# A change to a kernel

A Trainium2 kernel in raw Bass for eight cores. Each change is traced through the code before it is run; then its result is given, and at the end why.

## The inputs

The reference program's inputs, by name, type and shape, before any split over the cores:

~~~text
L0_attn_hidden_states: float32 [2, 512, 512]
L0_attn_w_qa: float32 [512, 192]
L0_attn_g_qa: float32 [192]
L0_attn_w_qb: float32 [192, 6144]
L0_attn_w_kva: float32 [512, 128]
L0_attn_g_kva: float32 [64]
L0_attn_w_kvb: float32 [64, 8192]
L0_attn_w_o: float32 [4096, 512]
L0_ffn_lora_A: float32 [8, 16, 512]
L0_ffn_lora_B: float32 [8, 512, 16]
L0_ffn_W: float32 [512, 512]
L0_ffn_bias: float32 [512]
L0_ffn_lora_weights: float32 [8]
L0_c: float32 [2, 512]
L0_wmod: float32 [512, 3072]
~~~

## The kernel

This version passes the check below. Parts that the changes do not touch are left out, as marked.

~~~python
from contextlib import ExitStack
import numpy as np
import concourse.bass as bass
from concourse import mybir
CORES = 8
B, S, H = 2, 512, 512
NH = 32
QR, KVR, RD, ND, VD = 192, 64, 64, 128, 128
P = 128
KT = S // P
HC = H // P
QRB = QR - P
LAT = QR + KVR + RD
WQ_COLS = QR + KVR
GH = 4
G = NH // GH
SECTIONS = 6
SCALING = (ND + RD) ** -0.5
EPS_LN, EPS_RMS = 1e-5, 1e-6
SHIFT_A, SCALE_A, GATE_A, SHIFT_B, SCALE_B, GATE_B = range(SECTIONS)
WARM_UP = 16
KEEP_WARM = 3
KEEP_WARM_EARLY = 4
KEEP_WARM_LATE = 5
PIECES = (slice(0, H // 2), slice(H // 2, 3 * H // 4), slice(3 * H // 4, H))
T_LAG = 3
WO_LAG = 7
O_LAG = 10
PROBS = 6
RAW_WQ = 3
WO_RING = 6
W_RING = 4
EARLY_ABSORB = 4
ABSORBED_IN = {3: 4, 5: 5, 11: 6, 15: 7}
GATE_A_AT, GATE_B_AT = 6, 19
GATE_STEPS = (7, 10, 14), (20, 22, 27)
SUM_AT = {GATE_A: 0, SHIFT_B: 1, GATE_B: 2, SCALE_B: 0}
SUMMED_IN = {GATE_A: (-2, -1, 0, 0), SHIFT_B: (10, 11, 11, 12), GATE_B: (15, 15, 18, 18), SCALE_B: (23, 26, 30, 31)}
def build(nc, x, c_col, w_lat, g_lat_q, g_lat_k, wq_pack, rope_pack, wv_pack, wo_pack, w_mod,
          lora_a, lora_b, lora_w, w_ffn, bias, ident_in, rope_q, rope_k, out):
    fp32 = mybir.dt.float32
    f32r = mybir.dt.float32r
    ALU = mybir.AluOpType
    ACT = mybir.ActivationFunctionType
    AX_X = mybir.AxisListType.X
    ctx = ExitStack()
    with ctx:
        def sb(name, shape, dt=fp32, where=ctx):
            return where.enter_context(nc.sbuf_tensor(name, shape, dt))
        def sem(name):
            return ctx.enter_context(nc.semaphore(name))
        ident = sb("ident", [P, P])
        x_own = sb("x_own", [P, H])
        ropeq = sb("ropeq", [P, 2, RD])
        ropek = sb("ropek", [P, 2, KT, RD])
        gq = sb("gq", [P, 2])
        gk = sb("gk", [P, KVR])
        bias_b = sb("bias_b", [P, H])
        c_in = sb("c_in", [P, HC])
        e_col = sb("e_col", [P, HC])
        s_col = sb("s_col", [P, HC])
        ones = sb("ones", [P, P])
        mod_col = sb("mod_col", [P, 4, HC])
        stats = sb("stats", [P, KT, 6])
        mv = sb("mv", [P, KT, 2])
# ... lines 66 to 71 left out
        mod_sum = sb("mod_sum", [P, 3, H])
        gates = sb("gates", [P, 2, H])
        kt_hi = sb("kt_hi", [P, S], f32r)
        kt_lo = sb("kt_lo", [P, S], f32r)
# ... lines 76 to 119 left out
        lora_b_sb = sb("lora_b_sb", [P, H])
        lora_w_sb = sb("lora_w_sb", [P, 1])
        w_ffn_sb = sb("w_ffn_sb", [P, HC, H])
        lora_h = sb("lora_h", [P, P])
        late = ExitStack()
        x2 = sb("x2", [P, H], where=late)
# ... lines 126 to 130 left out
        ps = [ctx.enter_context(nc.psum_tensor(f"ps{i}", [P, S], fp32)) for i in range(8)]
        s_bank, t_bank, pv_bank, q_bank, v_bank, o_bank = ps[0:2], ps[2:4], ps[4], ps[5], ps[6], ps[7]
        turn_bank, q_lat_bank, mod_bank = ps[0:4], ps[4], ps[5]
        kv_bank, kt_bank = (ps[6], ps[2]), ps[0:2]
        ld_c, ld_ident, ld_lat_q, ld_lat_k, ld_rope, ld_gain, ld_bias, ld_lora, ld_ffn, stored = (
            sem(n) for n in ("ld_c", "ld_ident", "ld_lat_q", "ld_lat_k", "ld_rope", "ld_gain", "ld_bias", "ld_lora", "ld_ffn",
                             "stored"))
        ld_x = [sem(f"ld_x{t}") for t in range(KT)]
        ld_mod = [[sem(f"ld_mod{s}_{k}") for k in range(HC)] for s in range(SECTIONS)]
        ld_wq, ld_rw, ld_wvo = ([sem(f"{n}{g}") for g in range(G)] for n in ("ld_wq", "ld_rw", "ld_wvo"))
        dve_step, pool_step = sem("dve_step"), sem("pool_step")
        ones_ready, e_ready, silu_ready, shift_ready, var_ready, sd_ready, xn_act, xn_dve, turned, mod_done, mod_ready = (
            sem(n) for n in ("ones_ready", "e_ready", "silu_ready", "shift_ready", "var_ready", "sd_ready", "xn_act", "xn_dve",
                             "turned", "mod_done", "mod_ready"))
        own_modulated, rest_act, rest_dve = (sem(n) for n in ("own_modulated", "rest_act", "rest_dve"))
        q_lat_done, kv_done, q_squared, k_squared, q_nrm, k_nrm, q_tok_ready, kp_ready, kc_ready = (
            sem(n) for n in ("q_lat_done", "kv_done", "q_squared", "k_squared", "q_nrm", "k_nrm",
                             "q_tok_ready", "kp_ready", "kc_ready"))
        scale_act, scale_added = sem("scale_act"), sem("scale_added")
        scale_summed, k_rope_copied, k_roped = (sem(n) for n in ("scale_summed", "k_rope_copied", "k_roped"))
        q_lat_turned, k_turned, qlat_hi, qlat_lo, kt_hi_ready, kt_lo_ready = (
            sem(n) for n in ("q_lat_turned", "k_turned", "qlat_hi", "qlat_lo", "kt_hi_ready", "kt_lo_ready"))
        absorbed, w_hi_ready, w_lo_ready, rope_hi_ready, rope_lo_ready = (
            sem(n) for n in ("absorbed", "w_hi_ready", "w_lo_ready", "rope_hi_ready", "rope_lo_ready"))
        q_done, q_copied, q_roped, qt_done, q_hi_ready, q_lo_ready = (
            sem(n) for n in ("q_done", "q_copied", "q_roped", "qt_done", "q_hi_ready", "q_lo_ready"))
        s_done, max_ready, exp_done, rec_ready, normed, normed_dve, t_done, t_hi_ready, t_lo_ready = (
            sem(n) for n in ("s_done", "max_ready", "exp_done", "rec_ready", "normed", "normed_dve", "t_done", "t_hi_ready",
                             "t_lo_ready"))
        pv_done, x_ready, v_done, v_hi_ready, v_lo_ready, wo_hi_ready, wo_lo_ready, o_done = (
            sem(n) for n in ("pv_done", "x_ready", "v_done", "v_hi_ready", "v_lo_ready", "wo_hi_ready", "wo_lo_ready",
                             "o_done"))
        chunk_summed = sem("chunk_summed")
        mod2_ready = sem("mod2_ready")
        o_half, w_ffn_gated = sem("o_half"), sem("w_ffn_gated")
        wo_lo_dve, gate_size = sem("wo_lo_dve"), sem("gate_size")
        pv_half, mod_summed, mod_used, extra_copied, gate_abs, gate_ready, lora_b_ready = (
            sem(n) for n in ("pv_half", "mod_summed", "mod_used", "extra_copied", "gate_abs", "gate_ready",
                             "lora_b_ready"))
        x2_ready, var2_ready, sd2_ready, xn2_ready, turned2, h2_act, h2_dve, lora_done, lora_ready, xb_ready = (
            sem(n) for n in ("x2_ready", "var2_ready", "sd2_ready", "xn2_ready", "turned2", "h2_act", "h2_dve",
                             "lora_done", "lora_ready", "xb_ready"))
        ffn_done, y_ready = sem("ffn_done"), sem("y_ready")
        block = ctx.enter_context(nc.Block())
        def slots():
            return range(NH)
        def tokens(t):
            return x_own[:, :] if t == 0 else x_rest[:, t - 1, :]
        def group_in(g):
            return g if 0 <= g < G else None
        def absorb_bank(g):
            return (o_bank, t_bank[1], o_bank, v_bank)[g] if g < EARLY_ABSORB else v_bank
        def key_half(k):
            tiles = slice(2 * k, 2 * k + 2)
            return tiles, slice(2 * k * P, 2 * (k + 1) * P), kv_bank[k][:, 0:2 * P].rearrange("p (t d) -> p t d", d=P)
        def copied_before(i):
            return 2 if GATE_B_AT < i else 0
        def on_vector(i):
            return i >= WO_LAG and i % GH == GH - 1
        def split_on_vector(m):
            return m in (NH - 5, NH - 3, NH - 1)
        def wo_split_by(m):
            before = sum(split_on_vector(n) for n in range(m + 1))
            return (wo_lo_dve, before) if split_on_vector(m) else (wo_lo_ready, m + 1 - before)
        def ffn_bank(k):
            return (t_bank[1], pv_bank, v_bank)[k][:, 0:PIECES[k].stop - PIECES[k].start]
        def queries_by(g):
            return g + 2 if g >= 0 else 0
        def query_part(g, half):
            heads = slice(2 * half, 2 * half + 2) if g == 0 else slice(0, GH)
            return (half + 1 if g == 0 else queries_by(g), heads, slice(heads.start * P, heads.stop * P),
                    q_lat_bank if g == 0 and half else q_bank)
        def values_of(g):
            return v_hi[:, g % 2, :], v_lo[:, g % 2, :]
        def normed_by(i):
            before = sum(on_vector(n) for n in range(i + 1))
            return (normed_dve, before) if on_vector(i) else (normed, i + 1 - before)
        def wait_count(eng, semaphore, count):
            if count > 0:
                eng.wait_ge(semaphore, count)
        @block.sync
        def _(sp):
            def load_wq(g):
                if g >= RAW_WQ:
                    sp.wait_ge(absorbed, g - RAW_WQ + 1)
                    sp.wait_ge(rope_lo_ready, 2 * (g - RAW_WQ + 1))
                sp.dma_start(wq_in[:, g % RAW_WQ], wq_pack[g]).then_inc(ld_wq[g], 16)
                sp.dma_start(rope_in[:, g % RAW_WQ], rope_pack[g]).then_inc(ld_rw[g], 16)
            def load_wo(g):
                if g >= 2:
                    sp.wait_ge(v_done, g - 1)
                    sp.wait_ge(wo_lo_ready, GH * (g - 1))
                sp.dma_start(wv_in[:, g % 2], wv_pack[g]).then_inc(ld_wvo[g], 16)
                sp.dma_start(wo_in[:, g % 2], wo_pack[g]).then_inc(ld_wvo[g], 16)
            def load_mod(section, sections_before):
                wait_count(sp, mod_summed, sections_before)
                for k in range(HC):
                    sp.dma_start(wm[:, k, :], w_mod[section, :, k, :]).then_inc(ld_mod[section][k], 16)
            sp.dma_start(c_in[:, :], c_col).then_inc(ld_c, 16)
            sp.dma_start(x_own[:, :], x[0:P, :]).then_inc(ld_x[0], 16)
            sp.dma_start(ident[:, :], ident_in).then_inc(ld_ident, 16)
            for place, section in enumerate((SCALE_A, SHIFT_A)):
                for k in range(HC):
                    sp.dma_start(wm_a[:, place, k, :], w_mod[section, :, k, :]).then_inc(ld_mod[section][k], 16)
            for t in range(1, KT):
                sp.dma_start(x_rest[:, t - 1, :], x[t * P:(t + 1) * P, :]).then_inc(ld_x[t], 16)
            sp.dma_start(w_l[:, :, 0:QR], w_lat[:, :, 0:QR]).then_inc(ld_lat_q, 16)
            sp.dma_start(w_l[:, :, QR:LAT], w_lat[:, :, QR:LAT]).then_inc(ld_lat_k, 16)
            load_wq(0)
            sp.dma_start(gq[:, :], g_lat_q).then_inc(ld_gain, 16)
            sp.dma_start(gk[:, :], g_lat_k.partition_broadcast(P)).then_inc(ld_gain, 16)
            sp.dma_start(ropek[:, :, :, :], rope_k).then_inc(ld_rope, 16)
            sp.dma_start(ropeq[:, :, :], rope_q).then_inc(ld_rope, 16)
            load_mod(GATE_A, 0)
            for g in range(1, RAW_WQ):
                load_wq(g)
            load_wq(3)
            load_wo(0)
            load_wq(4)
            load_wo(1)
            for g in range(5, G):
                load_wq(g)
            for g in range(2, G):
                if g <= 4:
                    load_mod((SHIFT_B, GATE_B, SCALE_B)[g - 2], g + 1)
                load_wo(g)
                if g == 5:
                    sp.dma_start(bias_b[:, :], bias.partition_broadcast(P)).then_inc(ld_bias, 16)
                    sp.dma_start(lora_a_sb[:, :, :], lora_a).then_inc(ld_lora, 16)
                    sp.dma_start(lora_b_sb[:, :], lora_b).then_inc(ld_lora, 16)
                    sp.dma_start(lora_w_sb[:, :], lora_w).then_inc(ld_lora, 16)
                    sp.dma_start(w_ffn_sb[:, :, :], w_ffn).then_inc(ld_ffn, 16)
            for k, cols in enumerate(PIECES):
                sp.wait_ge(y_ready, k + 1)
                sp.dma_start(out[:, cols], y[:, cols]).then_inc(stored, 16)
            sp.wait_ge(stored, 16 * len(PIECES))
        @block.tensor
        def _(pe):
            mm = nc.tensor.matmul
            turn = nc.tensor.transpose
            def mod_columns(bank, col, place):
                for n in range(HC):
                    last = mm(bank[:, col + n:col + n + 1], mod_sum[:, place, n * P:(n + 1) * P], ones[:, 0:1],
                              start=True, stop=True)
                return last
            def mod_rows(bank, place):
                return mm(bank[:, :], ones[:, :], mod_sum[:, place, :], start=True, stop=True)
            def absorb(g):
                pe.wait_ge(ld_wq[g], 16)
                bank = absorb_bank(g)
                for h in range(GH):
                    w_k = wq_in[:, g % RAW_WQ, h, QR:WQ_COLS]
                    mm(bank[:, h * P:h * P + KVR], wq_in[:, g % RAW_WQ, h, 0:P], w_k, start=True, stop=True)
                    last = mm(bank[0:QRB, h * P + KVR:(h + 1) * P], wq_in[:, g % RAW_WQ, h, P:QR], w_k,
                              start=True, stop=True)
                last.then_inc(absorbed, 1)
            def query(g, half=0):
# ... lines 288 to 295 left out
                else:
                    pe.wait_ge(q_lo_ready, queries_by(g - 1))
                hi_a = wh[:, g % W_RING, 0, heads].rearrange("p h d -> p (h d)")
                lo_a = wl[:, g % W_RING, heads].rearrange("p h d -> p (h d)")
# ... lines 300 to 306 left out
            def turn_query(g, half=0):
                count, heads, _, bank = query_part(g, half)
                pe.wait_ge(q_roped, count)
                for h in range(heads.start, heads.stop):
                    last = turn(bank[:, h * P:(h + 1) * P], qs[:, h, :], ident[:, :])
                last.then_inc(qt_done, 1)
            def keep_warm(count, bank=o_bank):
                for _ in range(count):
                    mm(bank[:, 0:P], ones[:, :], ones[:, :], start=True, stop=True)
            def key_latents(t):
                for c in range(HC):
                    last = mm(kv_bank[t // 2][:, t % 2 * P:(t % 2 + 1) * P], h_t[:, c, t * P:(t + 1) * P], w_l[:, c, QR:LAT],
                              start=(c == 0), stop=(c == HC - 1))
                if t % 2:
                    last.then_inc(kv_done, 1)
            def turn_keys(k):
                pe.wait_ge(kp_ready, k + 1)
                pe.wait_ge(k_roped, k + 1)
                for t in range(2):
                    last = turn(kt_bank[k][:, t * P:(t + 1) * P], kp[:, 2 * k + t, :], ident[:, :])
                last.then_inc(k_turned, 1)
# ... lines 328 to 330 left out
            def turn_tokens(t):
                pe.wait_ge(xn_act if t < 2 else xn_dve, t + 1 if t < 2 else t - 1)
                for c in range(HC):
                    last = turn(turn_bank[c][:, t * P:(t + 1) * P], xn[:, t, c * P:(c + 1) * P], ident[:, :])
                last.then_inc(turned, 1)
# ... lines 336 to 346 left out
            keep_warm(KEEP_WARM)
            pe.wait_ge(mod_summed, 2)
            mod_columns(mod_bank, HC, 1).then_inc(mod_done, 1)
            keep_warm(KEEP_WARM)
            pe.wait_ge(ld_lat_q, 16)
# ... lines 352 to 375 left out
            def scores(i):
# ... lines 377 to 379 left out
                if new_queries:
                    pe.wait_ge(q_hi_ready, count)
                if i == 0:
                    pe.wait_ge(kt_lo_ready, 1)
# ... lines 384 to 387 left out
                if new_queries:
                    pe.wait_ge(q_lo_ready, count)
                mm(bank[:, :], q_lo[:, g % 2, cols], kt_hi[:, :], start=False, stop=False)
                if i == 0:
                    pe.wait_ge(kt_lo_ready, 2)
                mm(bank[:, :], q_hi[:, g % 2, cols], kt_lo[:, :], start=False, stop=True).then_inc(s_done, 1)
            def turn_probs(i):
                pe.wait_ge(*normed_by(i))
                if i == 1:
                    pe.wait_ge(w_lo_ready, 2 * 2)
                wait_count(pe, t_lo_ready, i - 1)
                for j in range(KT):
                    last = turn(t_bank[i % 2][:, j * P:(j + 1) * P], probs[:, i % PROBS, j * P:(j + 1) * P], ident[:, :])
                last.then_inc(t_done, 1)
            def weigh_latents(g, part):
                if part is pt_hi:
                    pe.wait_ge(t_hi_ready, GH * (g + 1))
                    if g == 0:
                        pe.wait_ge(kc_ready, 2)
                    wait_count(pe, x_ready, g)
                else:
                    pe.wait_ge(t_lo_ready, GH * (g + 1))
                for j in range(KT):
                    last = mm(pv_bank[:, :], kc[:, j, :], part[:, g % 2, j].rearrange("p h q -> p (h q)"),
                              start=(part is pt_hi and j == 0), stop=(part is pt_lo and j == KT - 1))
                last.then_inc(pv_half if part is pt_hi else pv_done, 1)
            def values(g):
                pe.wait_ge(ld_wvo[g], 32)
                pe.wait_ge(x_ready, g + 1)
                wait_count(pe, v_lo_ready, g)
                wait_count(pe, w_lo_ready, 2 * min(G, EARLY_ABSORB + g + 2))
                wait_count(pe, extra_copied, copied_before(GH * (g + 2) + 1))
                for h in range(GH):
                    cols = slice(h * P, (h + 1) * P)
                    last = mm(v_bank[:, cols], wv_in[:, g % 2, h, :], x_sb[:, cols], start=True, stop=True)
                last.then_inc(v_done, 1)
            def project(m):
                g, h = divmod(m, GH)
                if h == 0:
                    pe.wait_ge(v_hi_ready, g + 1)
                    pe.wait_ge(v_lo_ready, g + 1)
                if m == 0:
                    pe.wait_ge(extra_copied, 1)
                pe.wait_ge(*wo_split_by(m))
                cols, r = slice(h * P, (h + 1) * P), m % WO_RING
                hi, lo = values_of(g)
                mm(o_bank[:, :], lo[:, cols], wo_hi[:, r, :], start=(m == 0), stop=False)
                mm(o_bank[:, :], hi[:, cols], wo_lo[:, r, :], start=False, stop=False)
                mm(o_bank[:, :], hi[:, cols], wo_hi[:, r, :], start=False, stop=(m == NH - GH - 1)).then_inc(o_done, 1)
            def project_last_group():
                hi, lo = values_of(G - 1)
                pe.wait_ge(v_hi_ready, G)
                pe.wait_ge(v_lo_ready, G)
                for k in range(2):
                    pe.wait_ge(exp_done, NH)
                    half = slice(k * H // 2, (k + 1) * H // 2)
                    for h in range(GH):
                        m = NH - GH + h
                        pe.wait_ge(*wo_split_by(m))
                        cols, r = slice(h * P, (h + 1) * P), m % WO_RING
                        bank = s_bank[k][:, 0:H // 2]
                        mm(bank, lo[:, cols], wo_hi[:, r, half], start=(h == 0), stop=False)
                        mm(bank, hi[:, cols], wo_lo[:, r, half], start=False, stop=False)
                        last = mm(bank, hi[:, cols], wo_hi[:, r, half], start=False, stop=(h == GH - 1))
                    last.then_inc(o_half, 1)
            for i in slots():
                g, r = divmod(i, GH)
# ... lines 455 to 457 left out
                if i + 2 in (2, 3):
                    pe.wait_ge(w_lo_ready, 2 * (i + 1))
                    absorb(i + 2)
                if r == 0 and group_in(g + 1):
                    query(g + 1)
                if r == 1 and group_in(g - 2) is not None:
                    values(g - 2)
                if r < 2 and i >= O_LAG:
                    project(i - O_LAG)
                if r == 2 and group_in(g + 1):
                    turn_query(g + 1)
                if r == 2 and i >= O_LAG:
                    project(i - O_LAG)
                if r >= 2 and group_in(g - 1) is not None:
                    weigh_latents(g - 1, (pt_hi, pt_lo)[r - 2])
                if r == 3 and i >= O_LAG:
                    project(i - O_LAG)
                if i in ABSORBED_IN:
                    wait_count(pe, v_lo_ready, g - 1)
                    wait_count(pe, w_lo_ready, 2 * ABSORBED_IN[i])
                    absorb(ABSORBED_IN[i])
                if i == GATE_A_AT:
                    pe.wait_ge(mod_summed, 3)
                    mod_rows(o_bank, SUM_AT[GATE_A]).then_inc(mod_used, 1)
                if i == GATE_B_AT:
                    pe.wait_ge(v_lo_ready, g - 1)
                    pe.wait_ge(w_lo_ready, 2 * G)
                    pe.wait_ge(mod_summed, 5)
                    mod_rows(v_bank, SUM_AT[GATE_B]).then_inc(mod_used, 1)
            first_left = NH - O_LAG
            turn_probs(NH - 3)
            project(first_left)
            turn_probs(NH - 2)
            project(first_left + 1)
            turn_probs(NH - 1)
            values(G - 2)
            weigh_latents(G - 1, pt_hi)
            weigh_latents(G - 1, pt_lo)
            project(first_left + 2)
            values(G - 1)
            for m in range(first_left + 3, NH - GH):
                project(m)
            project_last_group()
            pe.wait_ge(v_lo_ready, G)
            pe.wait_ge(mod_summed, 6)
            mod_columns(v_bank, 0, SUM_AT[SCALE_B])
            mod_columns(v_bank, HC, SUM_AT[SHIFT_B]).then_inc(mod_used, 1)
            keep_warm(KEEP_WARM_LATE, q_bank)
            for c in range(HC):
                pe.wait_ge(xn2_ready, c // 2 + 1)
                last = turn(s_bank[c // 2][:, c % 2 * P:(c % 2 + 1) * P], xn2[:, c * P:(c + 1) * P], ident[:, :])
                if c % 2:
                    last.then_inc(turned2, 1)
            keep_warm(KEEP_WARM - 1, q_bank)
            pe.wait_ge(ld_lora, 48)
            for c in range(HC):
                pe.wait_ge(h2_dve if c < 2 else h2_act, c % 2 + 1)
                last = mm(t_bank[0][:, 0:P], lora_a_sb[:, c, :], h2[:, c, :], start=(c == 0), stop=(c == HC - 1))
            last.then_inc(lora_done, 1)
            for k, cols in enumerate(PIECES):
                bank = ffn_bank(k)
                for c in range(HC):
                    if k == 0:
                        pe.wait_ge(w_ffn_gated, c + 1)
                    mm(bank, h2[:, c, :], w_ffn_sb[:, c, cols], start=(c == 0), stop=False)
                if k == 0:
                    pe.wait_ge(lora_ready, 1)
                    pe.wait_ge(lora_b_ready, 2)
                mm(bank, lora_h[:, :], lora_b_sb[:, cols], start=False, stop=True).then_inc(ffn_done, 1)
        @block.vector
        def _(dve):
            v = nc.vector
            chain = [0]
            def link(ins):
                chain[0] += 1
                ins.then_inc(dve_step, 1)
                dve.wait_ge(dve_step, chain[0])
            dve.wait_ge(ones_ready, 2)
            dve.wait_ge(e_ready, 1)
            link(v.tensor_scalar(e_col[:, :], e_col[:, :], 1.0, None, ALU.add))
            link(v.reciprocal(e_col[:, :], e_col[:, :]))
            v.tensor_tensor(s_col[:, :], c_in[:, :], e_col[:, :], ALU.mult).then_inc(silu_ready, 1)
            def sum_chunk(place, rows, k, cols=slice(0, H)):
                total = mod_sum[:, place, cols]
                if k == 0:
                    return v.tensor_scalar(total, rows, s_col[:, 0:1], None, ALU.mult)
                return v.scalar_tensor_tensor(total, rows, s_col[:, k:k + 1], total, ALU.mult, ALU.add)
            def norm_tokens(n):
                tiles = (range(1), range(1, KT))[n]
                for t in tiles:
                    dve.wait_ge(ld_x[t], 16)
                    last = v.bn_stats(stats[:, t, :], tokens(t))
                link(last)
                for t in tiles:
                    last = v.bn_aggr(mv[:, t, :], stats[:, t, :])
                last.then_inc(var_ready, 1)
            def norm_scales(n):
                part = (slice(0, 1), slice(1, KT))[n]
                dve.wait_ge(var_ready, n + 1)
                dve.wait_ge(sd_ready, n + 1)
                link(v.reciprocal(rs[:, part], sd[:, part]))
                v.scalar_tensor_tensor(shift[:, part], mv[:, part, 0], -1.0, rs[:, part], ALU.mult,
                                       ALU.mult).then_inc(shift_ready, 1)
# ... lines 561 to 584 left out
            def absorbed_low(g):
                dve.wait_ge(w_hi_ready, 2 * (g + 1))
                bank = absorb_bank(g)
                parts = bank[:, :].rearrange("p (h a d) -> p a h d", a=2, d=KVR)
                v.tensor_tensor(wl[:, g % W_RING, :, 0:KVR], parts[:, 0], wh[:, g % W_RING, 0, :, 0:KVR].bitcast(fp32),
                                ALU.subtract).then_inc(w_lo_ready, 1)
                v.tensor_tensor(wh[QRB:P, g % W_RING, 1, :, 0:KVR], parts[0:QRB, 1],
                                wh[0:QRB, g % W_RING, 1, :, 0:KVR].bitcast(fp32), ALU.subtract).then_inc(w_lo_ready, 1)
            def rope_query(g, which=0):
                count, heads, _, _ = query_part(g, which)
                dve.wait_ge(q_copied, count)
                def by_head(table):
                    return table.unsqueeze(1).broadcast_to((P, heads.stop - heads.start, table.shape[1]))
                half = RD // 2
                v.tensor_tensor(q_cos[:, heads, :], qs[:, heads, KVR:P], by_head(ropeq[:, 0, :]), ALU.mult)
                v.tensor_tensor(q_sin[:, heads, 0:half], qs[:, heads, KVR + half:P], by_head(ropeq[:, 1, 0:half]),
                                ALU.mult)
                link(v.tensor_tensor(q_sin[:, heads, half:RD], qs[:, heads, KVR:KVR + half],
                                     by_head(ropeq[:, 1, half:RD]), ALU.mult))
                v.tensor_tensor(qs[:, heads, KVR:P], q_cos[:, heads, :], q_sin[:, heads, :], ALU.add).then_inc(q_roped, 1)
            def query_low(g, half=0):
                count, _, cols, bank = query_part(g, half)
                dve.wait_ge(q_hi_ready, count)
                v.tensor_tensor(q_lo[:, g % 2, cols], bank[:, cols], q_hi[:, g % 2, cols].bitcast(fp32),
                                ALU.subtract).then_inc(q_lo_ready, 1)
            def sum_sections(i):
                for n, (section, summed_in) in enumerate(SUMMED_IN.items()):
                    for k in range(HC):
                        if summed_in[k] != i:
                            continue
                        dve.wait_ge(ld_mod[section][k], 16)
                        if k == 0 and section == SCALE_B:
                            dve.wait_ge(gate_ready, 1)
                        if k > 0:
                            dve.wait_ge(chunk_summed, (HC - 1) * n + k)
                        sum_chunk(SUM_AT[section], wm[:, k, :], k).then_inc(chunk_summed if k < HC - 1 else mod_summed, 1)
            dve.wait_ge(q_nrm, 1)
            link(v.tensor_scalar(nrm[:, 0:1], nrm[:, 0:1], QR ** -0.5 / SCALING, EPS_RMS / SCALING, ALU.mult, ALU.add))
# ... lines 623 to 628 left out
            for c in range(2):
                v.tensor_scalar(h_t[:, c, P:S], turn_bank[c][:, P:S], mod_col[:, 0, c:c + 1],
                                mod_col[:, 1, c:c + 1], ALU.mult, ALU.add).then_inc(rest_dve, 1)
            dve.wait_ge(mod_done, 1)
            sum_sections(-2)
# ... lines 634 to 638 left out
            def norm_keys(k):
                tiles, _, lat = key_half(k)
                sums = slice(1 + 2 * k, 3 + 2 * k)
                dve.wait_ge(k_nrm, k + 1)
                link(v.tensor_scalar(nrm[:, sums], nrm[:, sums], KVR ** -0.5, EPS_RMS, ALU.mult, ALU.add))
                link(v.reciprocal(rms[:, sums], nrm[:, sums]))
                for t in range(2):
                    last = v.scalar_tensor_tensor(kp[:, 2 * k + t, 0:KVR], lat[:, t, 0:KVR],
                                                  rms[:, 1 + 2 * k + t:2 + 2 * k + t], gk[:, :], ALU.mult, ALU.mult)
                last.then_inc(kp_ready, 1)
            def keys_low(k):
                _, keys, _ = key_half(k)
                dve.wait_ge(kt_hi_ready, k + 1)
                v.tensor_tensor(kt_lo[:, keys], kt_bank[k][:, 0:2 * P], kt_hi[:, keys].bitcast(fp32),
                                ALU.subtract).then_inc(kt_lo_ready, 1)
# ... lines 654 to 663 left out
            def finish_gate(kind, step):
# ... lines 665 to 671 left out
                else:
                    dve.wait_ge(extra_copied, kind + 1)
                    dve.wait_ge(gate_size, kind + 1)
                    v.scalar_tensor_tensor(gate, gate, -1.0, size, ALU.add, ALU.mult).then_inc(gate_ready, 1)
            def finish_gates(i, steps):
                for kind in range(2):
                    for step in steps:
                        if GATE_STEPS[kind][step] == i:
                            finish_gate(kind, step)
            def normalise(i):
                b = i % PROBS
                dve.wait_ge(exp_done, i + 1)
                v.reciprocal(row_rec[:, b:b + 1], row_sum[:, b:b + 1]).then_inc(rec_ready, 1)
                if on_vector(i):
                    dve.wait_ge(rec_ready, i + 1)
                    v.tensor_scalar(probs[:, b, :], probs[:, b, :], row_rec[:, b:b + 1], None,
                                    ALU.mult).then_inc(normed_dve, 1)
            def probs_low(i):
                g, h = divmod(i, GH)
                dve.wait_ge(t_hi_ready, i + 1)
                v.tensor_tensor(pt_lo[:, g % 2, :, h, :], t_bank[i % 2][:, :].rearrange("p (j q) -> p j q", q=P),
                                pt_hi[:, g % 2, :, h, :].bitcast(fp32), ALU.subtract).then_inc(t_lo_ready, 1)
            def values_low(g):
                hi, lo = values_of(g)
                dve.wait_ge(v_hi_ready, g + 1)
                v.tensor_tensor(lo, v_bank[:, :], hi.bitcast(fp32), ALU.subtract).then_inc(v_lo_ready, 1)
            def wo_low(m):
                dve.wait_ge(wo_hi_ready, m + 1)
                v.tensor_tensor(wo_lo[:, m % WO_RING, :], wo_in[:, m // GH % 2, m % GH, :],
                                wo_hi[:, m % WO_RING, :].bitcast(fp32), ALU.subtract).then_inc(wo_lo_dve, 1)
# ... lines 702 to 731 left out
            dve.wait_ge(ld_lora, 48)
            v.tensor_scalar(lora_b_sb[:, :], lora_b_sb[:, :], lora_w_sb[:, 0:1], 2.0, ALU.mult,
                            ALU.mult).then_inc(lora_b_ready, 1)
            values_low(G - 1)
            wo_low(NH - 1)
            dve.wait_ge(gate_ready, 1)
            dve.wait_ge(o_done, NH - GH)
            link(v.tensor_tensor(x2[:, :], o_bank[:, :], gates[:, 0, :], ALU.mult))
            link(v.tensor_tensor(x2[:, :], x2[:, :], x_own[:, :], ALU.add))
            halves = [slice(k * H // 2, (k + 1) * H // 2) for k in range(2)]
            for k, cols in enumerate(halves):
                dve.wait_ge(o_half, k + 1)
                v.tensor_tensor(y[:, cols], s_bank[k][:, 0:H // 2], gates[:, 0, cols], ALU.mult).then_inc(dve_step, 1)
                chain[0] += 1
                if k == 1:
                    dve.wait_ge(x2_ready, 1)
                    v.bn_stats(stats[:, 0, :], x2[:, halves[0]])
                dve.wait_ge(dve_step, chain[0])
                v.tensor_tensor(x2[:, cols], x2[:, cols], y[:, cols], ALU.add).then_inc(x2_ready, 1)
            dve.wait_ge(x2_ready, 2)
            link(v.bn_stats(stats[:, 1, :], x2[:, halves[1]]))
            v.bn_aggr(mv[:, 0, :], stats[:, 0:2, :].rearrange("p k s -> p (k s)")).then_inc(var2_ready, 1)
            dve.wait_ge(sd2_ready, 1)
            link(v.reciprocal(rs[:, 0:1], sd[:, 0:1]))
            for k in range(2):
                cols = slice(k * H // 2, (k + 1) * H // 2)
                v.tensor_scalar(xn2[:, cols], x2[:, cols], mv[:, 0, 0:1], rs[:, 0:1], ALU.subtract,
                                ALU.mult).then_inc(xn2_ready, 1)
            dve.wait_ge(turned2, 1)
            dve.wait_ge(mod2_ready, 2)
            for c in range(2):
                v.tensor_scalar(h2[:, c, :], s_bank[0][:, c * P:(c + 1) * P], mod_col[:, 2, c:c + 1],
                                mod_col[:, 3, c:c + 1], ALU.mult, ALU.add).then_inc(h2_dve, 1)
            dve.wait_ge(gate_ready, 2)
            dve.wait_ge(lora_b_ready, 1)
            v.tensor_tensor(lora_b_sb[:, :], lora_b_sb[:, :], gates[:, 1, :], ALU.mult).then_inc(lora_b_ready, 1)
            dve.wait_ge(xb_ready, 1)
            for k, cols in enumerate(PIECES):
                dve.wait_ge(ffn_done, k + 1)
                v.tensor_tensor(y[:, cols], ffn_bank(k), x2[:, cols], ALU.add).then_inc(y_ready, 1)
        @block.scalar
        def _(act):
            a = nc.scalar
            act.wait_ge(ld_c, 16)
            a.activation(e_col[:, :], c_in[:, :], ACT.Exp, scale=-1.0).then_inc(e_ready, 1)
            def deviations(n):
                part = (slice(0, 1), slice(1, KT))[n]
                act.wait_ge(var_ready, n + 1)
                a.activation(sd[:, part], mv[:, part, 1], ACT.Sqrt, bias=eps_ln[:, :]).then_inc(sd_ready, 1)
            def norm_tile(n):
                act.wait_ge(shift_ready, n + 1)
                a.activation(xn[:, n, :], tokens(n), ACT.Identity, scale=rs[:, n:n + 1],
                             bias=shift[:, n:n + 1]).then_inc(xn_act, 1)
            def modulate(chunks, cols, done):
                for c in chunks:
                    a.activation(h_t[:, c, cols], turn_bank[c][:, cols], ACT.Identity, scale=mod_col[:, 0, c:c + 1],
                                 bias=mod_col[:, 1, c:c + 1]).then_inc(done, 1)
            deviations(0)
            norm_tile(0)
            act.wait_ge(silu_ready, 1)
            for k in range(HC):
                act.wait_ge(ld_mod[SCALE_A][k], 16)
                rows = wm_a[:, 0, k, 0:H // 2]
                a.activation(rows, rows, ACT.Copy, scale=s_col[:, k:k + 1]).then_inc(scale_act, 1)
            act.wait_ge(mod_done, 1)
            a.activation(mod_col[:, 0, :], mod_bank[:, 0:HC], ACT.Identity, bias=ones[:, 0:1]).then_inc(mod_ready, 1)
            a.activation(mod_col[:, 1, :], mod_bank[:, HC:2 * HC], ACT.Copy).then_inc(mod_ready, 1)
            act.wait_ge(turned, 1)
            act.wait_ge(mod_ready, 2)
# ... lines 801 to 804 left out
            def rope_high(g):
                act.wait_ge(ld_rw[g], 16)
                wait_count(act, q_done, queries_by(g - W_RING))
                a.activation(wh[:, g % W_RING, :, :, KVR:P], rope_in[:, g % RAW_WQ], ACT.Copy).then_inc(rope_hi_ready, 1)
            def absorbed_high(g):
                act.wait_ge(absorbed, g + 1)
                wait_count(act, q_done, queries_by(g - W_RING))
                bank = absorb_bank(g)
                parts = bank[:, :].rearrange("p (h a d) -> p a h d", a=2, d=KVR)
                a.activation(wh[:, g % W_RING, 0, :, 0:KVR], parts[:, 0], ACT.Copy).then_inc(w_hi_ready, 1)
                a.activation(wh[0:QRB, g % W_RING, 1, :, 0:KVR], parts[0:QRB, 1], ACT.Copy).then_inc(w_hi_ready, 1)
            def copy_query(g, half=0):
                count, heads, cols, bank = query_part(g, half)
                act.wait_ge(q_done, count)
                wait_count(act, qt_done, queries_by(g - 1))
                a.activation(qs[:, heads, :], bank[:, cols].rearrange("p (h d) -> p h d", d=P),
                             ACT.Copy).then_inc(q_copied, 1)
            def query_high(g, half=0):
                count, _, cols, bank = query_part(g, half)
                act.wait_ge(qt_done, count)
                wait_count(act, s_done, GH * (g - 1))
                a.activation(q_hi[:, g % 2, cols], bank[:, cols], ACT.Copy).then_inc(q_hi_ready, 1)
            act.wait_ge(q_lat_done, 1)
            a.activation(kp[:, 0:2, :].rearrange("p t d -> p (t d)")[:, 0:QR], q_lat_bank[:, 0:QR], ACT.Square, accum_out=ssq[:, 0:1]).then_inc(q_squared, 1)
# ... lines 829 to 839 left out
            def square_keys(k):
                tiles, _, lat = key_half(k)
                sums = slice(1 + 2 * k, 3 + 2 * k)
                act.wait_ge(kv_done, k + 1)
                a.activation(k_raw[:, tiles, :], lat[:, :, KVR:P], ACT.Copy).then_inc(k_rope_copied, 1)
                for t in range(2):
                    col = 1 + 2 * k + t
                    a.activation(sq_k[:, 2 * k + t, :], lat[:, t, 0:KVR], ACT.Square,
                                 accum_out=ssq[:, col:col + 1]).then_inc(k_squared, 1)
                act.wait_ge(k_squared, 2 * (k + 1))
                a.activation(nrm[:, sums], ssq[:, sums], ACT.Sqrt).then_inc(k_nrm, 1)
            def keys_high(k):
                _, keys, _ = key_half(k)
                act.wait_ge(k_turned, k + 1)
                a.activation(kt_hi[:, keys], kt_bank[k][:, 0:2 * P], ACT.Copy).then_inc(kt_hi_ready, 1)
            square_keys(0)
            square_keys(1)
# ... lines 857 to 865 left out
            def split_wo(m):
                if m % GH == 0:
                    act.wait_ge(ld_wvo[m // GH], 32)
                wait_count(act, o_done, m - WO_RING + 1)
                a.activation(wo_hi[:, m % WO_RING, :], wo_in[:, m // GH % 2, m % GH, :], ACT.Copy).then_inc(wo_hi_ready, 1)
            def copy_weighed(g):
                act.wait_ge(pv_done, g + 1)
                wait_count(act, v_done, g)
                a.activation(x_sb[:, :], pv_bank[:, :], ACT.Copy).then_inc(x_ready, 1)
            def values_high(g):
                act.wait_ge(v_done, g + 1)
                wait_count(act, o_done, GH * (g - 1))
                a.activation(values_of(g)[0], v_bank[:, :], ACT.Copy).then_inc(v_hi_ready, 1)
            def probs_high(i):
                g, h = divmod(i, GH)
                act.wait_ge(t_done, i + 1)
                if h == 0:
                    wait_count(act, pv_done, g - 1)
                a.activation(pt_hi[:, g % 2, :, h, :], t_bank[i % 2][:, :].rearrange("p (j q) -> p j q", q=P),
                             ACT.Copy).then_inc(t_hi_ready, 1)
            for i in slots():
                g, r = divmod(i, GH)
                if r == 0 and group_in(g - 2) is not None:
                    copy_weighed(g - 2)
                if i - 1 in ABSORBED_IN:
# ... lines 891 to 893 left out
                if i >= T_LAG:
                    probs_high(i - T_LAG)
                if r == 1 and group_in(g - 2) is not None:
                    values_high(g - 2)
                act.wait_ge(max_ready, i + 1)
                wait_count(act, t_done, i - PROBS + 1)
                a.activation(probs[:, i % PROBS, :], s_bank[i % 2][:, :], ACT.Exp,
                             bias=neg_max[:, i % PROBS:i % PROBS + 1],
                             accum_out=row_sum[:, i % PROBS:i % PROBS + 1]).then_inc(exp_done, 1)
                if r == 0 and group_in(g + 1):
                    copy_query(g + 1)
                if i + 2 in (2, 3):
                    rope_high(i + 2)
                    absorbed_high(i + 2)
                if r == 2 and group_in(g + 1):
                    query_high(g + 1)
                if i + 1 in ABSORBED_IN:
                    rope_high(ABSORBED_IN[i + 1])
                if i in (GATE_A_AT, GATE_B_AT):
                    kind = (GATE_A_AT, GATE_B_AT).index(i)
                    act.wait_ge(mod_used, kind + 1)
                    a.activation(mod_sum[:, SUM_AT[(GATE_A, GATE_B)[kind]], :], (o_bank, v_bank)[kind][:, :], ACT.Abs).then_inc(gate_abs, 1)
            copy_weighed(G - 2)
            probs_high(NH - 3)
            split_wo(NH - 7)
            probs_high(NH - 2)
            split_wo(NH - 6)
            probs_high(NH - 1)
            values_high(G - 2)
            split_wo(NH - 5)
            split_wo(NH - 4)
            copy_weighed(G - 1)
            split_wo(NH - 3)
            values_high(G - 1)
            split_wo(NH - 2)
            split_wo(NH - 1)
            a.activation(table[:, :], ssq[:, 0:1], ACT.Sqrt)
            act.wait_ge(var2_ready, 1)
            a.activation(sd[:, 0:1], mv[:, 0, 1:2], ACT.Sqrt, bias=eps_ln[:, :]).then_inc(sd2_ready, 1)
            act.wait_ge(mod_used, 3)
            a.activation(mod_col[:, 2, :], v_bank[:, 0:HC], ACT.Identity, bias=ones[:, 0:1]).then_inc(mod2_ready, 1)
            a.activation(mod_col[:, 3, :], v_bank[:, HC:2 * HC], ACT.Copy).then_inc(mod2_ready, 1)
            act.wait_ge(turned2, 2)
            act.wait_ge(mod2_ready, 2)
            for c in range(2, HC):
                a.activation(h2[:, c, :], s_bank[1][:, (c - 2) * P:(c - 1) * P], ACT.Identity,
                             scale=mod_col[:, 2, c:c + 1], bias=mod_col[:, 3, c:c + 1]).then_inc(h2_act, 1)
            act.wait_ge(lora_done, 1)
            a.activation(lora_h[:, :], t_bank[0][:, 0:P], ACT.Copy).then_inc(lora_ready, 1)
        @block.gpsimd
        def _(pool):
            gp = nc.gpsimd
            chain = [0]
            def link(ins):
                chain[0] += 1
                ins.then_inc(pool_step, 1)
                pool.wait_ge(pool_step, chain[0])
            gp.memset(ones[:, :], 1.0).then_inc(ones_ready, 1)
            gp.memset(eps_ln[:, :], EPS_LN).then_inc(ones_ready, 1)
            part = [wm_a[:, 0, k, 0:H // 2] for k in range(HC)]
            total = mod_sum[:, 0, 0:H // 2]
            pool.wait_ge(scale_act, 2)
            gp.tensor_tensor(total, part[0], part[1], ALU.add).then_inc(scale_added, 1)
            def rope_low(g):
                pool.wait_ge(rope_hi_ready, g + 1)
                raw = rope_in[:, g % RAW_WQ]
                gp.tensor_tensor(wl[:, g % W_RING, :, KVR:P], raw[:, 0], wh[:, g % W_RING, 0, :, KVR:P].bitcast(fp32),
                                 ALU.subtract).then_inc(rope_lo_ready, 1)
                pool.wait_ge(rope_lo_ready, 2 * g + 1)
                gp.tensor_tensor(wh[QRB:P, g % W_RING, 1, :, KVR:P], raw[QRB:P, 1],
                                 wh[QRB:P, g % W_RING, 1, :, KVR:P].bitcast(fp32), ALU.subtract).then_inc(rope_lo_ready, 1)
                pool.wait_ge(rope_lo_ready, 2 * g + 2)
            def rope_keys(k):
                tiles, _, _ = key_half(k)
                half = RD // 2
                pool.wait_ge(k_rope_copied, k + 1)
                gp.tensor_tensor(kp[:, tiles, KVR:P], k_raw[:, tiles, :], ropek[:, 0, tiles, :], ALU.mult)
                gp.tensor_tensor(k_rot[:, tiles, 0:half], k_raw[:, tiles, half:RD], ropek[:, 1, tiles, 0:half], ALU.mult)
                link(gp.tensor_tensor(k_rot[:, tiles, half:RD], k_raw[:, tiles, 0:half], ropek[:, 1, tiles, half:RD],
                                      ALU.mult))
                gp.tensor_tensor(kp[:, tiles, KVR:P], kp[:, tiles, KVR:P], k_rot[:, tiles, :],
                                 ALU.add).then_inc(k_roped, 1)
            rope_low(0)
            pool.wait_ge(ld_rope, 32)
            rope_keys(0)
            rope_keys(1)
            rope_low(1)
            pool.wait_ge(kp_ready, 2)
            gp.tensor_copy(kc[:, :, 0:KVR], kp[:, :, 0:KVR]).then_inc(kc_ready, 1)
            pool.wait_ge(kc_ready, 1)
            gp.tensor_tensor(kc[:, :, KVR:P], kp[:, :, 0:KVR], kc[:, :, 0:KVR].bitcast(fp32),
                             ALU.subtract).then_inc(kc_ready, 1)
            def wo_low(m):
                pool.wait_ge(wo_hi_ready, m + 1)
                gp.tensor_tensor(wo_lo[:, m % WO_RING, :], wo_in[:, m // GH % 2, m % GH, :],
                                 wo_hi[:, m % WO_RING, :].bitcast(fp32), ALU.subtract).then_inc(wo_lo_ready, 1)
            for i in slots():
                g, r = divmod(i, GH)
                n = i - 1
                if n >= 0 and not on_vector(n):
                    pool.wait_ge(rec_ready, n + 1)
                    gp.tensor_tensor(probs[:, n % PROBS, :], probs[:, n % PROBS, :],
                                     row_rec[:, n % PROBS:n % PROBS + 1].broadcast_to((P, S)),
                                     ALU.mult).then_inc(normed, 1)
                if i + 1 in (2, 3):
                    rope_low(i + 1)
                if i >= WO_LAG:
                    wo_low(i - WO_LAG)
                if i - 1 in ABSORBED_IN:
                    rope_low(ABSORBED_IN[i - 1])
            for m in range(NH - WO_LAG, NH):
                if not split_on_vector(m):
                    wo_low(m)
            pool.wait_ge(gate_ready, 2)
            pool.wait_ge(ld_bias, 16)
            link(gp.tensor_tensor(bias_b[:, :], bias_b[:, :], gates[:, 1, :], ALU.mult))
            pool.wait_ge(ld_ffn, 16)
            for c in range(HC):
                gp.tensor_tensor(w_ffn_sb[:, c, :], w_ffn_sb[:, c, :], gates[:, 1, :], ALU.mult).then_inc(w_ffn_gated, 1)
            pool.wait_ge(xn2_ready, 2)
            gp.tensor_tensor(x2[:, :], x2[:, :], bias_b[:, :], ALU.add).then_inc(xb_ready, 1)
def rope_tables():
    exponent = np.arange(0, RD, 2, dtype=np.float32) / np.float32(RD)
    inv_freq = np.float32(1.0) / np.power(10000.0, exponent.astype(np.float64)).astype(np.float32)
    angle = np.outer(np.arange(S, dtype=np.float32), inv_freq).astype(np.float32).astype(np.float64)
    cos = np.concatenate([np.cos(angle)] * 2, -1)
    sin = np.concatenate([-np.sin(angle), np.sin(angle)], -1)
    return np.stack([cos, sin]).reshape(2, KT, P, RD).transpose(2, 0, 1, 3).astype(np.float32)
def kernel(**inputs):
    import concourse.bacc as bacc
    from concourse.bass_utils import run_bass_kernel_spmd as run
    a = {name[3:]: np.asarray(value) for name, value in inputs.items()}
    def by_partition(w):
        return w.reshape(-1, P, w.shape[-1]).swapaxes(0, 1)
    w_qb = a["attn_w_qb"].reshape(QR, G, GH, ND + RD)
    w_kvb = a["attn_w_kvb"].reshape(KVR, G, GH, ND + VD)
    rows = np.r_[0:QR, P:QR]
    nope_t = w_qb[..., :ND].transpose(1, 3, 2, 0)
    w_k_t = w_kvb[..., :ND].transpose(1, 3, 2, 0)
    rope = w_qb[rows, :, :, ND:].reshape(2, P, G, GH, RD).transpose(2, 1, 0, 3, 4)
    w_v = w_kvb[np.r_[0:KVR, 0:KVR], :, :, ND:].transpose(1, 0, 2, 3)
    g_qa = a["attn_g_qa"]
    lora_w = a["ffn_lora_weights"]
    shared = {
        "w_lat": by_partition(np.concatenate([a["attn_w_qa"], a["attn_w_kva"]], 1)),
        "g_lat_q": np.stack([g_qa[:P], np.tile(g_qa[P:], 2)], 1),
# ... lines 1040 to 1057 left out
    for core in range(CORES):
# ... lines 1059 to 1069 left out
    args = [nc.dram_tensor(name, value.shape, mybir.dt.from_np(value.dtype), kind="ExternalInput").ap()
            for name, value in in_maps[0].items()]
    out = nc.dram_tensor("out", (P, H), mybir.dt.float32, kind="ExternalOutput").ap()
# ... lines 1073 to 1076 left out
~~~

## The check

Each version is built for the chip and then run in the instruction-level simulator with its race detector on. The run must end, and the outputs must be finite and agree with the reference within bounds. A version can fail by a data race, a semaphore race, a deadlock, NaN or inf, wrong values, a read of memory that it has not written, or a refusal by the build. The simulator fills memory that was never written with NaN and refuses most reads of bytes that still belong to an earlier tile.

## Change 1, to the kernel above

~~~diff
--- before.py
+++ after.py
@@ -33,9 +33,9 @@
 EARLY_ABSORB = 4
 ABSORBED_IN = {3: 4, 5: 5, 11: 6, 15: 7}
 GATE_A_AT, GATE_B_AT = 6, 19
-GATE_STEPS = (7, 10, 14), (20, 22, 27)
+GATE_STEPS = (7, 10, 14), (20, 21, 22)
 SUM_AT = {GATE_A: 0, SHIFT_B: 1, GATE_B: 2, SCALE_B: 0}
-SUMMED_IN = {GATE_A: (-2, -1, 0, 0), SHIFT_B: (10, 11, 11, 12), GATE_B: (15, 15, 18, 18), SCALE_B: (23, 26, 30, 31)}
+SUMMED_IN = {GATE_A: (-2, -1, 0, 0), SHIFT_B: (10, 11, 11, 12), GATE_B: (15, 15, 18, 18), SCALE_B: (23, 24, 26, 27)}
 def build(nc, x, c_col, w_lat, g_lat_q, g_lat_k, wq_pack, rope_pack, wv_pack, wo_pack, w_mod,
           lora_a, lora_b, lora_w, w_ffn, bias, ident_in, rope_q, rope_k, out):
     fp32 = mybir.dt.float32
@@ -162,7 +162,7 @@
                              "o_done"))
         chunk_summed = sem("chunk_summed")
         mod2_ready = sem("mod2_ready")
-        o_half, w_ffn_gated = sem("o_half"), sem("w_ffn_gated")
+        o_half = sem("o_half")
         wo_lo_dve, gate_size = sem("wo_lo_dve"), sem("gate_size")
         pv_half, mod_summed, mod_used, extra_copied, gate_abs, gate_ready, lora_b_ready = (
             sem(n) for n in ("pv_half", "mod_summed", "mod_used", "extra_copied", "gate_abs", "gate_ready",
@@ -489,8 +489,13 @@
             project(first_left)
             turn_probs(NH - 2)
             project(first_left + 1)
+            values(G - 2)
+            pe.wait_ge(q_hi_ready, queries_by(G - 1))
+            pe.wait_ge(q_lo_ready, queries_by(G - 1))
+            pe.wait_ge(mod_summed, 6)
+            mod_columns(q_bank, 0, SUM_AT[SCALE_B])
+            mod_columns(q_bank, HC, SUM_AT[SHIFT_B]).then_inc(mod_used, 1)
             turn_probs(NH - 1)
-            values(G - 2)
             weigh_latents(G - 1, pt_hi)
             weigh_latents(G - 1, pt_lo)
             project(first_left + 2)
@@ -498,10 +503,7 @@
             for m in range(first_left + 3, NH - GH):
                 project(m)
             project_last_group()
-            pe.wait_ge(v_lo_ready, G)
-            pe.wait_ge(mod_summed, 6)
-            mod_columns(v_bank, 0, SUM_AT[SCALE_B])
-            mod_columns(v_bank, HC, SUM_AT[SHIFT_B]).then_inc(mod_used, 1)
+            pe.wait_ge(mod2_ready, 2)
             keep_warm(KEEP_WARM_LATE, q_bank)
             for c in range(HC):
                 pe.wait_ge(xn2_ready, c // 2 + 1)
@@ -517,12 +519,12 @@
             for k, cols in enumerate(PIECES):
                 bank = ffn_bank(k)
                 for c in range(HC):
-                    if k == 0:
-                        pe.wait_ge(w_ffn_gated, c + 1)
+                    if k == 0 and c == 0:
+                        pe.wait_ge(ld_ffn, 16)
                     mm(bank, h2[:, c, :], w_ffn_sb[:, c, cols], start=(c == 0), stop=False)
                 if k == 0:
                     pe.wait_ge(lora_ready, 1)
-                    pe.wait_ge(lora_b_ready, 2)
+                    pe.wait_ge(lora_b_ready, 1)
                 mm(bank, lora_h[:, :], lora_b_sb[:, cols], start=False, stop=True).then_inc(ffn_done, 1)
         @block.vector
         def _(dve):
@@ -763,12 +765,11 @@
                 v.tensor_scalar(h2[:, c, :], s_bank[0][:, c * P:(c + 1) * P], mod_col[:, 2, c:c + 1],
                                 mod_col[:, 3, c:c + 1], ALU.mult, ALU.add).then_inc(h2_dve, 1)
             dve.wait_ge(gate_ready, 2)
-            dve.wait_ge(lora_b_ready, 1)
-            v.tensor_tensor(lora_b_sb[:, :], lora_b_sb[:, :], gates[:, 1, :], ALU.mult).then_inc(lora_b_ready, 1)
-            dve.wait_ge(xb_ready, 1)
             for k, cols in enumerate(PIECES):
                 dve.wait_ge(ffn_done, k + 1)
-                v.tensor_tensor(y[:, cols], ffn_bank(k), x2[:, cols], ALU.add).then_inc(y_ready, 1)
+                link(v.tensor_tensor(y[:, cols], ffn_bank(k), gates[:, 1, cols], ALU.mult))
+                dve.wait_ge(xb_ready, 1)
+                v.tensor_tensor(y[:, cols], y[:, cols], x2[:, cols], ALU.add).then_inc(y_ready, 1)
         @block.scalar
         def _(act):
             a = nc.scalar
@@ -918,6 +919,9 @@
             split_wo(NH - 7)
             probs_high(NH - 2)
             split_wo(NH - 6)
+            act.wait_ge(mod_used, 3)
+            a.activation(mod_col[:, 2, :], q_bank[:, 0:HC], ACT.Identity, bias=ones[:, 0:1]).then_inc(mod2_ready, 1)
+            a.activation(mod_col[:, 3, :], q_bank[:, HC:2 * HC], ACT.Copy).then_inc(mod2_ready, 1)
             probs_high(NH - 1)
             values_high(G - 2)
             split_wo(NH - 5)
@@ -930,9 +934,6 @@
             a.activation(table[:, :], ssq[:, 0:1], ACT.Sqrt)
             act.wait_ge(var2_ready, 1)
             a.activation(sd[:, 0:1], mv[:, 0, 1:2], ACT.Sqrt, bias=eps_ln[:, :]).then_inc(sd2_ready, 1)
-            act.wait_ge(mod_used, 3)
-            a.activation(mod_col[:, 2, :], v_bank[:, 0:HC], ACT.Identity, bias=ones[:, 0:1]).then_inc(mod2_ready, 1)
-            a.activation(mod_col[:, 3, :], v_bank[:, HC:2 * HC], ACT.Copy).then_inc(mod2_ready, 1)
             act.wait_ge(turned2, 2)
             act.wait_ge(mod2_ready, 2)
             for c in range(2, HC):
@@ -1007,9 +1008,6 @@
             pool.wait_ge(gate_ready, 2)
             pool.wait_ge(ld_bias, 16)
             link(gp.tensor_tensor(bias_b[:, :], bias_b[:, :], gates[:, 1, :], ALU.mult))
-            pool.wait_ge(ld_ffn, 16)
-            for c in range(HC):
-                gp.tensor_tensor(w_ffn_sb[:, c, :], w_ffn_sb[:, c, :], gates[:, 1, :], ALU.mult).then_inc(w_ffn_gated, 1)
             pool.wait_ge(xn2_ready, 2)
             gp.tensor_tensor(x2[:, :], x2[:, :], bias_b[:, :], ALU.add).then_inc(xb_ready, 1)
 def rope_tables():
~~~

### Trace

1. Hunks in order.
- `GATE_STEPS[1]` becomes (20, 21, 22). SCALE_B chunks move to slots 23, 24, 26, 27.
- Semaphore `w_ffn_gated` goes.
- PE tail: `values(G - 2)` and both `mod_columns` move before `turn_probs(NH - 1)`, and the columns go to `q_bank` (ps[5]) instead of `v_bank` (ps[6]).
- PE after `project_last_group()`: the old block and its waits go; `mod2_ready` 2 is awaited.
- PE FFN: `ld_ffn` 16 replaces `w_ffn_gated`; `lora_b_ready` 1 replaces 2.
- DVE end: the bank is multiplied by `gates[:, 1]` into `y`, then `x2` is added; the `lora_b_sb` gating goes.
- ACT: the two `mod_col` copies move before `probs_high(NH - 1)` and read `q_bank`.
- Pool: gating of `w_ffn_sb` goes.

2. Section sums. SP loads SCALE_B at g = 4 behind `mod_summed` 5, which the GATE_B sum reaches at slot 18. Before it in SP order stands `load_wo(3)`: `v_done` 2 comes from `values(1)` at slot 13, and `wo_lo_ready` 8 from Pool slot 14. So the slot-24 and slot-27 sums need nothing later than themselves. The SCALE_B waits on `chunk_summed` (n = 3) are 10, 11, 12, in unchanged order; the last chunk brings `mod_summed` to 6.

3. Does SCALE_B overwrite place 0 of `mod_sum` too early? GATE_A used it, but `gate_ready` 1 is awaited at k = 0, and its final step is at slot 14. GATE_B's absolute value is in place 2, so the two cannot meet.

4. Gate B. Step 0 stays at 20, so the `extra_copied` 2 that `values(3)` awaits at slot 21 is not delayed by the new numbers. Step 2 prints waits on `extra_copied` 2 and `gate_size` 2. The ACT Abs comes from slot 19. The bodies of steps 0 and 1 and the DVE slot loop are left out, so their own links, and the calls at slots 21, 24 and 27, cannot be confirmed.

5. Are all readers of `q_bank` finished when the columns land? `queries_by(7)` = 9. Group 0 gives counts 1 and 2, groups 1 to 7 give 3 to 9. The new waits are `q_hi_ready` 9 and `q_lo_ready` 9, covering the last ACT read and the last DVE read of ps[5]. Query 7's matmuls and transposes are earlier on PE. No printed code uses the bank between these and the columns.

6. Column reads. PE waits `mod_summed` 6, covering places 0 and 1 (SHIFT_B finished at count 4). The eight one-column matmuls each use `start=True, stop=True`. Each clears the bank's bits and not its data, as the Trainium skill's PSUM page says, so finished columns survive. The last matmul raises `mod_used` from 2 to 3; matmuls complete in program order, so ACT sees all eight.

7. Can PE collide with ACT in ps[5]? The next PE write there is `keep_warm(KEEP_WARM_LATE, q_bank)`, behind `pe.wait_ge(mod2_ready, 2)`. Both ACT reads have completed by then. The skill makes any two engines in one bank and quadrant at once an error, and this wait orders them.

8. Deadlock in the tail. PE order: `turn_probs(29)`, `project(22)`, `turn_probs(30)`, `project(23)`, `values(6)`, columns, `turn_probs(31)`. ACT order: `copy_weighed(6)`, `probs_high(29)`, `split_wo(25)`, `probs_high(30)`, `split_wo(26)`, copies, `probs_high(31)`.
- `values(6)` needs `x_ready` 7: `copy_weighed(6)` needs `pv_done` 7 (slot 31) and `v_done` 6 (slot 29).
- Its `v_lo_ready` 6 was already awaited by `project(20)` at slot 30.
- Its `ld_wvo[6]` needs `v_done` 5 and `wo_lo_ready` 20, both from the loops.
- `split_wo(25)` needs `o_done` 20, `split_wo(26)` needs 21: projects 19 and 20, slots 29 and 30.
- `probs_high(30)` needs `t_done` 31, issued before `values(6)`.
- ACT's wait on `mod_used` 3 needs the columns, which need `mod_summed` 6 (slot 27) and query 7's splits, already needed by `scores(28)`.
- `turn_probs(31)` needs `t_lo_ready` 30, hence `t_hi_ready` 30, raised before the ACT copies.
The DVE tail is partly unprinted, but the new waits require only sums and splits placed in loop slots. No cycle is seen.

9. `v_bank` after the earlier `values(6)`. It overwrites group 5's values behind `v_lo_ready` 6; the DVE read follows `v_hi_ready`, so ACT is finished as well. `values(7)` waits for 7. `values_high(6)` still waits `v_done` 7.

10. Removed PE waits: `v_lo_ready` G and `mod_summed` 6. The FFN's third piece writes `v_bank`. `project_last_group` waits `v_hi_ready` and `v_lo_ready` G, so both readers are done. Piece 0 in `t_bank[1]` is covered by `t_lo_ready` 32 in `weigh_latents(7, pt_lo)`, and piece 1 in `pv_bank` by `x_ready` 8 in `values(7)`.

11. FFN operands. `w_ffn_sb` is now written only by its DMA, and `ld_ffn` 16 is the full count, awaited at k = 0, c = 0 before every later piece. `lora_b_sb` has one DVE write, which raises `lora_b_ready` to 1. The earlier `ld_lora` 48 wait covers `lora_a_sb`. The `h2` waits in the LoRA matmuls precede the pieces.

12. Arithmetic. Before: h2·(W g) + lora·(B g) + x2 + bias g. After: (h2·W + lora·B) g + (x2 + bias g). Pool still multiplies `bias_b` by the gate, so bias is gated once. Rounding differs only in order.

13. Final DVE loop. `gate_ready` 2 precedes it. The product reads one PSUM and one SBUF input, both at partition 0, fp32, which is legal. `link` waits for the write before the in-place add. `xb_ready` 1 precedes the first `x2` read; Pool's write follows `xn2_ready` 2. The earlier use of `y` ended with `x2_ready` 2. SP stores each piece only after `y_ready` k + 1, and the next piece has other columns. PE writing piece 1 or 2 is in a different bank from the one DVE reads.

14. `mod_col[:, 2:4]` is written earlier, but its printed earlier uses are places 0 and 1. DVE and ACT still wait `mod2_ready` 2. The removed Pool block signalled only `w_ffn_gated`; its `ld_ffn` wait now stands on PE.

15. Weighing. No printed line yields a fault. The riskiest access is the column write into `q_bank` between DVE's last read and ACT's copy, closed by `pe.wait_ge(q_lo_ready, queries_by(G - 1))` and `act.wait_ge(mod_used, 3)`. The remaining doubt is the unseen gate steps at closer spacing. The forecast is a pass.

Verdict before the run: it passes the check (chance of passing: 87 in 100).

### Result

The version passed the check. It also gave the right result on a Trainium2 chip.

## Why change 1 passed

A near version failed with a data race:

~~~text
PsumBankConflict: PSUM bank conflict (core 0): PE WRITE(ps7) and the earlier DVE READ(ps7) both use PSUM bank 7, partitions 0-31, and nothing orders them: the earlier instruction is DVE instruction #250 and engine PE is only synchronized with DVE instructions through #249.
Prior Instruction I-1688 : DVE TensorTensor wait:S[o_done]>=28 out=[dt.float32@x2_set:[[512, 128], [1, 512]]] in=[dt.float32@ps7_set:[[512, 128], [1, 512]], dt.float32@gates_set:[[1024, 128], [1, 512]]] op=AluOpType.mult  update:S[dve_step]++1
[cut]
~~~

From that version to this one:

~~~diff
--- before.py
+++ after.py
@@ -486,5 +486,4 @@
                     mod_rows(v_bank, SUM_AT[GATE_B]).then_inc(mod_used, 1)
             first_left = NH - O_LAG
-            warm_bank = o_bank
             turn_probs(NH - 3)
             project(first_left)
@@ -505,5 +504,6 @@
                 project(m)
             project_last_group()
-            keep_warm(KEEP_WARM_LATE, warm_bank)
+            pe.wait_ge(mod2_ready, 2)
+            keep_warm(KEEP_WARM_LATE, q_bank)
             for c in range(HC):
                 pe.wait_ge(xn2_ready, c // 2 + 1)
@@ -511,5 +511,5 @@
                 if c % 2:
                     last.then_inc(turned2, 1)
-            keep_warm(KEEP_WARM - 1, warm_bank)
+            keep_warm(KEEP_WARM - 1, q_bank)
             pe.wait_ge(ld_lora, 48)
             for c in range(HC):
@@ -920,4 +920,7 @@
             probs_high(NH - 2)
             split_wo(NH - 6)
+            act.wait_ge(mod_used, 3)
+            a.activation(mod_col[:, 2, :], q_bank[:, 0:HC], ACT.Identity, bias=ones[:, 0:1]).then_inc(mod2_ready, 1)
+            a.activation(mod_col[:, 3, :], q_bank[:, HC:2 * HC], ACT.Copy).then_inc(mod2_ready, 1)
             probs_high(NH - 1)
             values_high(G - 2)
@@ -932,7 +935,4 @@
             act.wait_ge(var2_ready, 1)
             a.activation(sd[:, 0:1], mv[:, 0, 1:2], ACT.Sqrt, bias=eps_ln[:, :]).then_inc(sd2_ready, 1)
-            act.wait_ge(mod_used, 3)
-            a.activation(mod_col[:, 2, :], q_bank[:, 0:HC], ACT.Identity, bias=ones[:, 0:1]).then_inc(mod2_ready, 1)
-            a.activation(mod_col[:, 3, :], q_bank[:, HC:2 * HC], ACT.Copy).then_inc(mod2_ready, 1)
             act.wait_ge(turned2, 2)
             act.wait_ge(mod2_ready, 2)
~~~

The weak point is where PE's warm-up matmuls land after `project_last_group()`. In the near version the first `keep_warm(KEEP_WARM_LATE, warm_bank)` wrote `o_bank`, which is ps7. DVE multiplies that bank by `gates[:, 0, :]` once `o_done` reaches 28. The message names exactly this pair: the PE write of ps7 and the DVE TensorTensor waiting `S[o_done]>=28`. PE never waits for that read before the first warm-up. `project_last_group()` uses `s_bank`, and its waits concern splits, values and `exp_done`.

The passing version leaves `o_bank` alone there and warms `q_bank`. That bank holds the modulation columns, so ACT must have copied them first: `pe.wait_ge(mod2_ready, 2)` orders this. The ACT copies also move ahead of `probs_high(NH - 1)`. In their old place, after `sd2_ready`, the wait would have held the warm-up back behind the variance; the order would still be closed. DVE's and ACT's earlier reads of `q_bank` are closed by `q_lo_ready` and `q_hi_ready` at 9.

The starting kernel was safe because it warmed `q_bank` and kept its columns in `v_bank`. The rule, from the message and the PSUM page: two engines' accesses to one bank and quadrant need an order. On a chip the near version could collide if the accesses overlapped (not run).

The trace in hindsight. The forecast was right. Steps 5 to 7 decided it: `q_lo_ready` and `q_hi_ready` at 9, then `mod2_ready` 2. They were not tied to `o_bank`, whose final DVE read the trace never set against the warm-up; no PE write to it follows here. Recounted: `values(6)` needs `x_ready` 7, `v_lo_ready` 6 and `wo_lo_ready` 20 for its load; `split_wo(25)` and `split_wo(26)` need `o_done` 20 and 21. Step 4 rested on the left-out gate steps and step 8's `scores(28)` claim on left-out lines; the passing run settles both doubts for the simulator, and the chip gave the right result.

To carry over. When dummy matmuls or a result are moved to another PSUM bank, list each other engine's last read of that bank and find the PE wait that follows it, before the first such write.
